# Attention pass rebuilt on 64-token chunks, with running state sums per chunk, a two-step software pipeline and fixed TensorE order

A Trainium2 kernel in Tile, reviewed for correctness before it was run.

## The reference

~~~python
import numpy as np
import jax
import jax.numpy as jnp
def _softmax(x, axis=-1):
    return jax.nn.softmax(x, axis=axis)
def _gelu(x):
    return jax.nn.gelu(x, approximate=True)
def _silu(x):
    return jax.nn.silu(x)
def _sigmoid(x):
    return jax.nn.sigmoid(x)
def _layernorm(x, axis=-1, eps=1e-05):
    m = jnp.mean(x, axis=axis, keepdims=True)
    v = jnp.var(x, axis=axis, keepdims=True)
    return (x - m) / jnp.sqrt(v + eps)
def _scatter_add(tgt, idx, src, axis=0):
    return tgt.at[idx].add(src)
def _segment_sum(src, seg, n):
    return jax.ops.segment_sum(src, seg, n)
kernel_name = 'mk_hybrid_d1_jaxref_r4_f2905c'
def setup_inputs(seed: int=0):
    np.random.seed(seed)
    _w = jnp.asarray
    def _L0_attn_a_setup():
        import jax, jax.numpy as jnp
        import numpy as np
        DIM = 256
        EPS = 1e-12
        def _rmsnorm(x, gamma):
            norm = jnp.sqrt(jnp.sum(x * x, axis=-1, keepdims=True))
            scale = jnp.asarray(np.sqrt(x.shape[-1]), x.dtype)
            return x / jnp.maximum(norm, EPS) * scale * gamma
        key = jax.random.key(seed)
        k1, k2, k3 = jax.random.split(key, 3)
        b, n, d = (2, 1024, DIM)
        x = jax.random.normal(k1, (b, n, d), dtype=jnp.float32)
        w_qkva = jax.random.normal(k2, (3 * d, d), dtype=jnp.float32) * (1.0 / np.sqrt(d))
        gamma = jnp.ones((d,), dtype=jnp.float32)
        return {'x': x, 'gamma': gamma, 'w_qkva': w_qkva}
    _L0_attn_a_in = _L0_attn_a_setup()
    def _L0_attn_b_setup():
        import jax, jax.numpy as jnp
        import numpy as np
        B, T, D = (2, 512, 256)
        H, DK, DV = (16, 64, 64)
        def _hla(x, W_q, W_k, W_v, W_o):
            b, t, _ = x.shape
            q = (x @ W_q).reshape(b, t, H, DK).transpose(1, 0, 2, 3)
            k = (x @ W_k).reshape(b, t, H, DK).transpose(1, 0, 2, 3)
            v = (x @ W_v).reshape(b, t, H, DV).transpose(1, 0, 2, 3)
            S_K0 = jnp.zeros((b, H, DK, DK), x.dtype)
            C_QV0 = jnp.zeros((b, H, DK, DV), x.dtype)
            G0 = jnp.zeros((b, H, DK, DV), x.dtype)
            def step(carry, qkv):
                S_K, C_QV, G = carry
                q_t, k_t, v_t = qkv
                k_C = jnp.einsum('bhk,bhkv->bhv', k_t, C_QV)
                G = G + k_t[..., :, None] * k_C[..., None, :]
                S_K = S_K + k_t[..., :, None] * k_t[..., None, :]
                C_QV = C_QV + q_t[..., :, None] * v_t[..., None, :]
                S_C = jnp.einsum('bhkj,bhjv->bhkv', S_K, C_QV)
                o_t = jnp.einsum('bhk,bhkv->bhv', q_t, S_C - G)
                return ((S_K, C_QV, G), o_t)
            _, outs = jax.lax.scan(step, (S_K0, C_QV0, G0), (q, k, v))
            out = outs.transpose(1, 0, 2, 3).reshape(b, t, H * DV)
            return out @ W_o
        key = jax.random.key(seed)
        ks = jax.random.split(key, 5)
        scale = 0.1 * (6.0 / (D + D)) ** 0.5
        return {'x': jax.random.normal(ks[0], (B, T, D), dtype=jnp.float32), 'W_q': jax.random.normal(ks[1], (D, H * DK), dtype=jnp.float32) * scale, 'W_k': jax.random.normal(ks[2], (D, H * DK), dtype=jnp.float32) * scale, 'W_v': jax.random.normal(ks[3], (D, H * DV), dtype=jnp.float32) * scale, 'W_o': jax.random.normal(ks[4], (H * DV, D), dtype=jnp.float32) * scale}
    _L0_attn_b_in = _L0_attn_b_setup()
    def _L0_ffn_setup():
        import jax, jax.numpy as jnp
        import numpy as np
        EMB = 256
        FF = 4 * EMB
        def _ternary(w):
            scale = jnp.maximum(jnp.mean(jnp.abs(w)), 1e-08)
            w_t = jnp.clip(jnp.round(w / scale), -1.0, 1.0)
            return w + jax.lax.stop_gradient(w_t - w)
        key = jax.random.key(seed)
        kx, k1, k2, kb1, kb2 = jax.random.split(key, 5)
        x = jax.random.normal(kx, (4, 512, EMB), dtype=jnp.float32)
        lim1 = 1.0 / np.sqrt(EMB)
        lim2 = 1.0 / np.sqrt(FF)
        W1 = jax.random.uniform(k1, (FF, EMB), jnp.float32, -lim1, lim1)
        b1 = jax.random.uniform(kb1, (FF,), jnp.float32, -lim1, lim1)
        W2 = jax.random.uniform(k2, (EMB, FF), jnp.float32, -lim2, lim2)
        b2 = jax.random.uniform(kb2, (EMB,), jnp.float32, -lim2, lim2)
        return {'x': x, 'W1': W1, 'b1': b1, 'W2': W2, 'b2': b2}
    _L0_ffn_in = _L0_ffn_setup()
    _d = {'L0_attn_a_x': _L0_attn_a_in['x'], 'L0_attn_a_gamma': _L0_attn_a_in['gamma'], 'L0_attn_a_w_qkva': _L0_attn_a_in['w_qkva'], 'L0_attn_b_W_q': _L0_attn_b_in['W_q'], 'L0_attn_b_W_k': _L0_attn_b_in['W_k'], 'L0_attn_b_W_v': _L0_attn_b_in['W_v'], 'L0_attn_b_W_o': _L0_attn_b_in['W_o'], 'L0_ffn_W1': _L0_ffn_in['W1'], 'L0_ffn_b1': _L0_ffn_in['b1'], 'L0_ffn_W2': _L0_ffn_in['W2'], 'L0_ffn_b2': _L0_ffn_in['b2']}
    _x0 = _d['L0_attn_a_x']
    _d['L0_attn_a_x'] = jax.random.normal(jax.random.fold_in(jax.random.key(seed), 1), (2, 2048, 256), dtype=_x0.dtype)
    del _x0
    return _d
def reference(L0_attn_a_x, L0_attn_a_gamma, L0_attn_a_w_qkva, L0_attn_b_W_q, L0_attn_b_W_k, L0_attn_b_W_v, L0_attn_b_W_o, L0_ffn_W1, L0_ffn_b1, L0_ffn_W2, L0_ffn_b2):
    def _L0_attn_a_ref(x, gamma, w_qkva):
        import jax, jax.numpy as jnp
        import numpy as np
        DIM = 256
        EPS = 1e-12
        def _rmsnorm(x, gamma):
            norm = jnp.sqrt(jnp.sum(x * x, axis=-1, keepdims=True))
            scale = jnp.asarray(np.sqrt(x.shape[-1]), x.dtype)
            return x / jnp.maximum(norm, EPS) * scale * gamma
        d = x.shape[-1]
        xn = _rmsnorm(x, gamma)
        qkva = jnp.einsum('bnd,ed->bne', xn, w_qkva)
        q, kv, a = (qkva[..., :d], qkva[..., d:2 * d], qkva[..., 2 * d:])
        a = jax.nn.sigmoid(a)
        def binary_operator(e_i, e_j):
            a_i, kv_i = e_i
            a_j, kv_j = e_j
            return (a_j * a_i, a_j * kv_i + kv_j)
        _, kv_scan = jax.lax.associative_scan(binary_operator, (a, kv), axis=1)
        return q * kv_scan
    def _L0_attn_b_ref(x, W_q, W_k, W_v, W_o):
        import jax, jax.numpy as jnp
        import numpy as np
        B, T, D = (2, 512, 256)
        H, DK, DV = (16, 64, 64)
        def _hla(x, W_q, W_k, W_v, W_o):
            b, t, _ = x.shape
            q = (x @ W_q).reshape(b, t, H, DK).transpose(1, 0, 2, 3)
            k = (x @ W_k).reshape(b, t, H, DK).transpose(1, 0, 2, 3)
            v = (x @ W_v).reshape(b, t, H, DV).transpose(1, 0, 2, 3)
            S_K0 = jnp.zeros((b, H, DK, DK), x.dtype)
            C_QV0 = jnp.zeros((b, H, DK, DV), x.dtype)
            G0 = jnp.zeros((b, H, DK, DV), x.dtype)
            def step(carry, qkv):
                S_K, C_QV, G = carry
                q_t, k_t, v_t = qkv
                k_C = jnp.einsum('bhk,bhkv->bhv', k_t, C_QV)
                G = G + k_t[..., :, None] * k_C[..., None, :]
                S_K = S_K + k_t[..., :, None] * k_t[..., None, :]
                C_QV = C_QV + q_t[..., :, None] * v_t[..., None, :]
                S_C = jnp.einsum('bhkj,bhjv->bhkv', S_K, C_QV)
                o_t = jnp.einsum('bhk,bhkv->bhv', q_t, S_C - G)
                return ((S_K, C_QV, G), o_t)
            _, outs = jax.lax.scan(step, (S_K0, C_QV0, G0), (q, k, v))
            out = outs.transpose(1, 0, 2, 3).reshape(b, t, H * DV)
            return out @ W_o
        return _hla(x, W_q, W_k, W_v, W_o)
    def _L0_ffn_ref(x, W1, b1, W2, b2):
        import jax, jax.numpy as jnp
        import numpy as np
        EMB = 256
        FF = 4 * EMB
        def _ternary(w):
            scale = jnp.maximum(jnp.mean(jnp.abs(w)), 1e-08)
            w_t = jnp.clip(jnp.round(w / scale), -1.0, 1.0)
            return w + jax.lax.stop_gradient(w_t - w)
        h = jnp.einsum('bsd,fd->bsf', x, _ternary(W1)) + b1
        h = jax.nn.gelu(h, approximate=False)
        out = jnp.einsum('bsf,df->bsd', h, _ternary(W2)) + b2
        return out
    x = L0_attn_a_x
    x = x + _L0_attn_a_ref(_layernorm(x, axis=-1), L0_attn_a_gamma, L0_attn_a_w_qkva)
    x = x + _L0_ffn_ref(_layernorm(x, axis=-1), L0_ffn_W1, L0_ffn_b1, L0_ffn_W2, L0_ffn_b2)
    x = x + _L0_attn_b_ref(_layernorm(x, axis=-1), L0_attn_b_W_q, L0_attn_b_W_k, L0_attn_b_W_v, L0_attn_b_W_o)
    x = x + _L0_ffn_ref(_layernorm(x, axis=-1), L0_ffn_W1, L0_ffn_b1, L0_ffn_W2, L0_ffn_b2)
    return x
_drawn_inputs = setup_inputs
def setup_inputs(seed=0):
    import zlib
    import numpy as np
    out = dict(_drawn_inputs(seed))
    spreads = {'L0_attn_a_gamma': (1.0, 0.2)}
    factors = {'L0_ffn_b1': 8.0, 'L0_ffn_b2': 200.0}
    for name, (base, spread) in spreads.items():
        noise = np.random.default_rng([zlib.crc32(name.encode()), seed]).standard_normal(out[name].shape)
        drawn = base * np.exp(spread * noise) if base else spread * noise
        out[name] = jnp.asarray(drawn.astype(out[name].dtype))
    for name, factor in factors.items():
        out[name] = (out[name] * factor).astype(out[name].dtype)
    return out
~~~

## The kernel before

This version passed the check below.

~~~python
from contextlib import ExitStack
import concourse.bass as bass
import concourse.tile as tile
from concourse import mybir
from concourse.masks import make_identity, make_upper_triangular
from concourse._compat import with_exitstack
FP = mybir.dt.float32
AF = mybir.ActivationFunctionType
ALU = mybir.AluOpType
AX = mybir.AxisListType
P = 128
B, T, D = 2, 2048, 256
ND = D // P
FF = 4 * D
NF = FF // P
H, DK = 16, 64
NPR = H * DK // P
NCH = B * T // P
CPB = T // P
BC = 4
BT = BC * P
NBLK = T // BT
HC = 2
HT = HC * P
LN_EPS = 1e-5
RMS_EPS = 1e-12
@with_exitstack
def tile_hybrid_kernel(
    ctx: ExitStack,
    tc: tile.TileContext,
    x: bass.AP,
    gamma: bass.AP,
    wqkva_t: bass.AP,
    w_q: bass.AP,
    w_k: bass.AP,
    w_v: bass.AP,
    w_o: bass.AP,
    w1_t: bass.AP,
    b1: bass.AP,
    w2_t: bass.AP,
    b2: bass.AP,
    out: bass.AP,
):
    nc = tc.nc
    xf = x.rearrange("b t d -> (b t) d")
    of = out.rearrange("b t d -> (b t) d")
    const = ctx.enter_context(tc.tile_pool(name="const", bufs=1))
    psum = ctx.enter_context(tc.tile_pool(name="psum", bufs=8, space=bass.MemoryType.PSUM))
    def bank(shape, name):
        return psum.tile(shape, FP, tag="ps", name=name)
    x_sb = const.tile([P, NCH, D], FP, name="x_sb")
    wqkva = const.tile([P, ND, 3 * D], FP, name="wqkva")
    gam = const.tile([P, ND], FP, name="gam")
    b1_sb = const.tile([P, NF], FP, name="b1_sb")
    b2_sb = const.tile([P, D], FP, name="b2_sb")
    w1 = const.tile([P, ND, FF], FP, name="w1")
    w2 = const.tile([P, NF, D], FP, name="w2")
    wq = const.tile([P, ND, H * DK], FP, name="wq")
    wk = const.tile([P, ND, H * DK], FP, name="wk")
    wv = const.tile([P, ND, H * DK], FP, name="wv")
    wo = const.tile([P, NPR, D], FP, name="wo")
    blocks = [b * CPB + k * BC for k in range(NBLK) for b in range(B)]
    def rows(ap, g0, n):
        return ap[g0 * P : (g0 + n) * P, :].rearrange("(c p) d -> p c d", p=P)
    for g0 in blocks:
        nc.sync.dma_start(out=x_sb[:, g0 : g0 + BC, :], in_=rows(xf, g0, BC))
    nc.gpsimd.dma_start(out=wqkva, in_=wqkva_t.rearrange("(c p) e -> p c e", p=P))
    nc.gpsimd.dma_start(out=gam, in_=gamma)
    nc.gpsimd.dma_start(out=w1, in_=w1_t.rearrange("(c p) e -> p c e", p=P))
    nc.gpsimd.dma_start(out=w2, in_=w2_t.rearrange("(c p) e -> p c e", p=P))
    nc.gpsimd.dma_start(out=b1_sb, in_=b1)
    nc.gpsimd.dma_start(out=b2_sb, in_=b2.partition_broadcast(P))
    for w_sb, w_in in ((wq, w_q), (wk, w_k), (wv, w_v), (wo, w_o)):
        nc.gpsimd.dma_start(out=w_sb, in_=w_in.rearrange("(c p) e -> p c e", p=P))
    ident = const.tile([P, P], FP, name="ident")
    make_identity(nc, ident)
    mask = const.tile([P, P], FP, name="mask")
    make_upper_triangular(nc, mask, val=1.0, diag=False)
    nc.gpsimd.affine_select(
        out=mask, in_=mask, compare_op=ALU.not_equal, fill=1.0, base=0,
        pattern=[[-1, P]], channel_multiplier=1,
    )
    ones = const.tile([P, P], FP, name="ones")
    nc.vector.memset(ones, 1.0)
    mhalf = const.tile([P, BC], FP, name="mhalf")
    nc.gpsimd.memset(mhalf, -0.5)
    def normed(pool, g0, n, rms=False):
        st = pool.tile([P, n, 6], FP, tag="st", name=f"st{g0}")
        mv = pool.tile([P, n, 2], FP, tag="mv", name=f"mv{g0}")
        rs = pool.tile([P, n], FP, tag="rs", name=f"rs{g0}")
        for c in range(n):
            nc.vector.bn_stats(st[:, c, :], x_sb[:, g0 + c, :])
            nc.vector.bn_aggr(mv[:, c, :], st[:, c, :])
        var = mv[:, :, 1]
        nc.gpsimd.tensor_scalar_add(rs, var, LN_EPS)
        nc.gpsimd.tensor_tensor(rs, rs, mhalf[:, :n], ALU.pow)
        if rms:
            ss = pool.tile([P, n], FP, tag="ss", name=f"ss{g0}")
            nc.gpsimd.tensor_tensor(ss, var, rs, ALU.mult)
            nc.gpsimd.tensor_tensor(ss, ss, rs, ALU.mult)
            nc.gpsimd.tensor_scalar(ss, ss, float(D), RMS_EPS * RMS_EPS, ALU.mult, ALU.max)
            nc.gpsimd.tensor_tensor(ss, ss, mhalf[:, :n], ALU.pow)
            nc.gpsimd.tensor_scalar_mul(ss, ss, float(D) ** 0.5)
            nc.gpsimd.tensor_tensor(rs, rs, ss, ALU.mult)
        xn = pool.tile([P, n, D], FP, tag="xn", name=f"xn{g0}")
        for c in range(n):
            nc.vector.tensor_scalar(
                xn[:, c, :], x_sb[:, g0 + c, :], mv[:, c, 0:1], rs[:, c : c + 1],
                ALU.subtract, ALU.mult,
            )
        xnT = pool.tile([P, ND, n * P], FP, tag="xnT", name=f"xnT{g0}")
        for d in range(ND):
            pt = bank([P, n * P], f"pt{g0}_{d}")
            for c in range(n):
                nc.tensor.transpose(
                    pt[:, c * P : (c + 1) * P], xn[:, c, d * P : (d + 1) * P], ident
                )
            if rms:
                nc.scalar.activation(xnT[:, d, :], pt, AF.Copy, scale=gam[:, d : d + 1])
            else:
                nc.scalar.copy(xnT[:, d, :], pt)
        return xnT
    def ternary(pool, w, name):
        wf = w.rearrange("p c e -> p (c e)")
        n = wf.shape[1]
        part = pool.tile([P, n // 64], FP, tag="part", name=f"part_{name}")
        nc.vector.tensor_reduce(
            part, wf.rearrange("p (a e) -> p a e", e=64), AX.X, ALU.add, apply_absolute_value=True
        )
        tot = pool.tile([P, 1], FP, tag="tot", name=f"tot_{name}")
        nc.vector.tensor_reduce(tot, part, AX.X, ALU.add)
        pm = bank([P, 1], f"pm_{name}")
        nc.tensor.matmul(pm, lhsT=ones, rhs=tot, start=True, stop=True)
        hs = pool.tile([P, 1], FP, tag="hs", name=f"hs_{name}")
        nc.vector.tensor_scalar(hs, pm, 1.0 / (P * n), 1e-8, ALU.mult, ALU.max)
        nc.vector.tensor_scalar_mul(hs, hs, 0.5)
        nhs = pool.tile([P, 1], FP, tag="nhs", name=f"nhs_{name}")
        nc.vector.tensor_scalar_mul(nhs, hs, -1.0)
        t = pool.tile([P, n], FP, tag="t", name=f"t_{name}")
        nc.vector.tensor_scalar(t, wf, hs, None, ALU.is_gt)
        nc.vector.scalar_tensor_tensor(t, wf, nhs, t, ALU.is_lt, ALU.subtract)
        nc.vector.tensor_tensor(t, wf, t, ALU.add)
        nc.vector.tensor_tensor(wf, wf, t, ALU.subtract)
    def scan_block(pool, g0, last):
        xnT = normed(pool, g0, BC, rms=True)
        for e in range(ND):
            ps = []
            for part in (2, 1, 0):
                pq = bank([P, BT], f"pq{g0}_{e}_{part}")
                col = part * D + e * P
                for d in range(ND):
                    nc.tensor.matmul(
                        pq, lhsT=wqkva[:, d, col : col + P], rhs=xnT[:, d, :],
                        start=(d == 0), stop=(d == ND - 1),
                    )
                ps.append(pq)
            pa, pkv, pq = ps
            a = pool.tile([P, BT], FP, tag="a", name=f"a{g0}_{e}")
            nc.scalar.activation(a, pa, AF.Sigmoid)
            sc = pool.tile([P, BT], FP, tag="sc", bufs=6, name=f"sc{g0}_{e}")
            before = last.get(e)
            nc.vector.tensor_tensor_scan(
                sc, a, pkv, 0.0 if before is None else before[:, BT - 1 : BT], ALU.mult, ALU.add
            )
            last[e] = sc
            y = pool.tile([P, BT], FP, tag="y", name=f"y{g0}_{e}")
            nc.vector.tensor_tensor(y, sc, pq, ALU.mult)
            py = bank([P, BC, P], f"py{g0}_{e}")
            for c in range(BC):
                nc.tensor.transpose(py[:, c, :], y[:, c * P : (c + 1) * P], ident)
            xs = x_sb[:, g0 : g0 + BC, e * P : (e + 1) * P]
            nc.vector.tensor_tensor(xs, xs, py, ALU.add)
    def ffn_block(pool, g0, store):
        xnT = normed(pool, g0, BC)
        hT = pool.tile([P, NF, BT], FP, tag="hT", name=f"hT{g0}")
        for f in range(NF):
            ph = bank([P, BT], f"ph{g0}_{f}")
            for d in range(ND):
                nc.tensor.matmul(
                    ph, lhsT=w1[:, d, f * P : (f + 1) * P], rhs=xnT[:, d, :],
                    start=(d == 0), stop=(d == ND - 1),
                )
            nc.scalar.activation(hT[:, f, :], ph, AF.Gelu, bias=b1_sb[:, f : f + 1])
        for c in range(0, BC, 2):
            po = bank([P, 2, D], f"po{g0}_{c}")
            for j in range(2):
                for f in range(NF):
                    nc.tensor.matmul(
                        po[:, j, :], lhsT=hT[:, f, (c + j) * P : (c + j + 1) * P], rhs=w2[:, f, :],
                        start=(f == 0), stop=(f == NF - 1),
                    )
            ob = pool.tile([P, 2, D], FP, tag="ob", name=f"ob{g0}_{c}")
            nc.vector.tensor_tensor(
                ob, po, b2_sb.unsqueeze(1).to_broadcast([P, 2, D]), ALU.add
            )
            xs = x_sb[:, g0 + c : g0 + c + 2, :]
            nc.gpsimd.tensor_tensor(xs, xs, ob, ALU.add)
        if store:
            nc.sync.dma_start(out=rows(of, g0, BC), in_=x_sb[:, g0 : g0 + BC, :])
    def attention(pool, state):
        s_bd, m_bd = [], []
        for b in range(B):
            for lst, nm in ((s_bd, "s"), (m_bd, "m")):
                t = state.tile([P, NPR, P], FP, name=f"{nm}_bd{b}")
                nc.gpsimd.memset(t, 0.0)
                lst.append(t)
        cur = {}
        def project(b, c):
            if c % HC == 0:
                xnT = normed(pool, b * CPB + c, HC)
                qT = pool.tile([P, NPR, HT], FP, tag="qT", bufs=3, name=f"qT{b}_{c}")
                for p0 in range(0, NPR, 2):
                    pq = bank([P, 2, HT], f"hq{b}_{c}_{p0}")
                    for j in range(2):
                        for d in range(ND):
                            nc.tensor.matmul(
                                pq[:, j, :], lhsT=wq[:, d, (p0 + j) * P : (p0 + j + 1) * P],
                                rhs=xnT[:, d, :], start=(d == 0), stop=(d == ND - 1),
                            )
                    nc.scalar.copy(qT[:, p0 : p0 + 2, :], pq)
                cur[b] = xnT, qT
            xnT, qT = cur[b]
            o = (c % HC) * P
            kN = pool.tile([P, H * DK], FP, tag="kN", name=f"kN{b}_{c}")
            vN = pool.tile([P, H * DK], FP, tag="vN", name=f"vN{b}_{c}")
            for w, t, nm in ((wk, kN, "k"), (wv, vN, "v")):
                for h in range(2):
                    pk = bank([P, 512], f"h{nm}{b}_{c}_{h}")
                    for d in range(ND):
                        nc.tensor.matmul(
                            pk, lhsT=xnT[:, d, o : o + P], rhs=w[:, d, h * 512 : (h + 1) * 512],
                            start=(d == 0), stop=(d == ND - 1),
                        )
                    nc.scalar.copy(t[:, h * 512 : (h + 1) * 512], pk)
            return qT[:, :, o : o + P], kN, vN
        def transposed(kN, b, c):
            kT = pool.tile([P, NPR, P], FP, tag="kT", name=f"kT{b}_{c}")
            for g in range(2):
                pk = bank([P, 4, P], f"hkT{b}_{c}_{g}")
                for j in range(4):
                    p = 4 * g + j
                    nc.tensor.transpose(pk[:, j, :], kN[:, p * P : (p + 1) * P], ident)
                nc.vector.tensor_copy(kT[:, 4 * g : 4 * g + 4, :], pk)
            return kT
        mask4 = mask.unsqueeze(1).to_broadcast([P, 4, P])
        def products(lT, g, qT, tag, name):
            pm = pool.tile([P, 2, 4, P], FP, tag=tag, name=name)
            banks = [bank([P, 4, P], f"{name}_{h}") for h in range(2)]
            for j in range(4):
                for half in range(2):
                    for h in range(2):
                        r = slice(h * DK, (h + 1) * DK)
                        o = slice(half * DK, (half + 1) * DK)
                        nc.tensor.matmul(
                            banks[h][o, j, :], lhsT=lT[r, j, o], rhs=qT[r, 4 * g + j, :],
                            start=True, stop=True,
                        )
            for h in range(2):
                nc.vector.tensor_tensor(pm[:, h], banks[h], mask4, ALU.mult)
            return pm
        def apply(pm, g, nat, bd, qT, first, tag, name):
            po = bank([P, 4, P], name + "p")
            for j in range(4):
                p = 4 * g + j
                if not first:
                    nc.tensor.matmul(
                        po[:, j, :], lhsT=bd[:, p, :], rhs=qT[:, p, :], start=True, stop=False
                    )
                for h in range(2):
                    nc.tensor.matmul(
                        po[h * DK : (h + 1) * DK, j, :],
                        lhsT=nat[:, p * P + h * DK : p * P + (h + 1) * DK], rhs=pm[:, h, j, :],
                        start=first, stop=True,
                    )
            res = pool.tile([P, 4, P], FP, tag=tag, bufs=4, name=name)
            nc.scalar.copy(res, po)
            return res
        def update(bd, left, right, name):
            pd = bank([P, NPR, DK], name)
            for p in range(NPR):
                for h in range(2):
                    cols = slice(p * P + h * DK, p * P + (h + 1) * DK)
                    nc.tensor.matmul(
                        pd[h * DK : (h + 1) * DK, p, :], lhsT=left[:, cols], rhs=right[:, cols],
                        start=True, stop=True,
                    )
            for h in range(2):
                r = slice(h * DK, (h + 1) * DK)
                nc.vector.tensor_tensor(bd[r, :, r], bd[r, :, r], pd[r], ALU.add)
        steps = [(b, c) for c in range(CPB) for b in range(B)]
        now = project(*steps[0])
        kT = transposed(now[1], *steps[0])
        for i, (b, c) in enumerate(steps):
            qT, kN, vN = now
            first, final = c == 0, c == CPB - 1
            ahead = steps[i + 1] if i + 1 < len(steps) else None
            nm = f"{b}_{c}"
            p1 = [products(kT[:, 4 * g : 4 * g + 4, :], g, qT, "p1", f"p1_{nm}_{g}") for g in range(2)]
            uT = [apply(p1[g], g, kN, s_bd[b], qT, first, "uT", f"uT{nm}_{g}") for g in range(2)]
            if not final:
                update(s_bd[b], kN, kN, f"ds{nm}")
            if ahead:
                now = project(*ahead)
            p2 = [products(uT[g], g, qT, "p2", f"p2_{nm}_{g}") for g in range(2)]
            if not final:
                uN = pool.tile([P, H * DK], FP, tag="uN", name=f"uN{nm}")
                for g in range(2):
                    pu = bank([P, 4, P], f"hu{nm}_{g}")
                    for j in range(4):
                        nc.tensor.transpose(pu[:, j, :], uT[g][:, j, :], ident)
                    nc.vector.tensor_copy(
                        uN[:, g * 512 : (g + 1) * 512], pu.rearrange("p a e -> p (a e)")
                    )
            if ahead:
                kT = transposed(now[1], *ahead)
            oT = [apply(p2[g], g, vN, m_bd[b], qT, first, "oT", f"oT{nm}_{g}") for g in range(2)]
            if not final:
                update(m_bd[b], uN, vN, f"dm{nm}")
            py = bank([P, D], f"hy{nm}")
            for p in range(NPR):
                nc.tensor.matmul(
                    py, lhsT=oT[p // 4][:, p % 4, :], rhs=wo[:, p, :],
                    start=(p == 0), stop=(p == NPR - 1),
                )
            xs = x_sb[:, b * CPB + c, :]
            nc.vector.tensor_tensor(xs, xs, py, ALU.add)
    with tc.tile_pool(name="scan", bufs=2) as scan_pool, tc.tile_pool(name="ffn1", bufs=2) as ffn_pool:
        last = [{} for _ in range(B)]
        with tc.tile_pool(name="tern", bufs=2) as tern_pool:
            for i, g0 in enumerate(blocks):
                scan_block(scan_pool, g0, last[g0 // CPB])
                if i == 0:
                    ternary(tern_pool, w1, "w1")
                if i == 1:
                    ternary(tern_pool, w2, "w2")
        for g0 in blocks:
            ffn_block(ffn_pool, g0, store=False)
    with tc.tile_pool(name="attn", bufs=2) as attn_pool, tc.tile_pool(name="state", bufs=1) as state_pool:
        attention(attn_pool, state_pool)
    with tc.tile_pool(name="ffn2", bufs=2) as ffn_pool:
        for g0 in blocks:
            ffn_block(ffn_pool, g0, store=True)
def kernel(**inputs):
    import numpy as _np
    import concourse.bacc as _bacc
    import concourse.tile as _tile
    from concourse import mybir as _mybir
    from concourse.bass_utils import run_bass_kernel_spmd as _run
    def given(name):
        return _np.asarray(inputs[name])
    laid_out = {
        "x": given("L0_attn_a_x"),
        "gamma": given("L0_attn_a_gamma").reshape(ND, P).T,
        "wqkva_t": given("L0_attn_a_w_qkva").T,
        "w_q": given("L0_attn_b_W_q"),
        "w_k": given("L0_attn_b_W_k"),
        "w_v": given("L0_attn_b_W_v"),
        "w_o": given("L0_attn_b_W_o"),
        "w1_t": given("L0_ffn_W1").T,
        "b1": given("L0_ffn_b1").reshape(NF, P).T,
        "w2_t": given("L0_ffn_W2").T,
        "b2": given("L0_ffn_b2"),
    }
    nc = _bacc.Bacc("TRN2", target_bir_lowering=False, num_devices=1)
    arrays, args = {}, []
    for name, a in laid_out.items():
        a = _np.ascontiguousarray(a)
        arrays[f"in_{name}_dram"] = a
        args.append(nc.dram_tensor(f"in_{name}_dram", a.shape, _mybir.dt.from_np(a.dtype), kind="ExternalInput").ap())
    out = nc.dram_tensor("out_0_dram", (B, T, D), _mybir.dt.float32, kind="ExternalOutput").ap()
    with _tile.TileContext(nc) as tc:
        tile_hybrid_kernel(tc, *args, out)
    r = _run(nc, [arrays], core_ids=[0])
    return r.results[0]["out_0_dram"]
~~~

## The change

The attention pass now treats each 128-token step as two 64-token chunks. Masked products are then only 64×64, and the running sums S and M are kept as compact [P, NPR, 64] tiles with a new tile per chunk. The state contribution (`inter`) and the in-chunk contribution (`intra`) accumulate into the same PSUM banks at different times. The second half of step s-1 is interleaved with the first half of step s and the projections of step s+1. TensorE is held to program order with `tc.manual_schedule(engines={mybir.EngineType.PE})`, so that the hand-made interleave survives scheduling.

~~~diff
--- before.py
+++ after.py
@@ -19,8 +19,9 @@
 CPB = T // P
 BC = 4
 BT = BC * P
 NBLK = T // BT
+CH = 64
 HC = 2
 HT = HC * P
 LN_EPS = 1e-5
 RMS_EPS = 1e-12
@@ -79,8 +80,12 @@
     nc.gpsimd.affine_select(
         out=mask, in_=mask, compare_op=ALU.not_equal, fill=1.0, base=0,
         pattern=[[-1, P]], channel_multiplier=1,
     )
+    mask2 = const.tile([P, CH], FP, name="mask2")
+    for c in range(2):
+        r = slice(c * CH, (c + 1) * CH)
+        nc.gpsimd.tensor_copy(mask2[r, :], mask[r, r])
     ones = const.tile([P, P], FP, name="ones")
     nc.vector.memset(ones, 1.0)
     mhalf = const.tile([P, BC], FP, name="mhalf")
     nc.gpsimd.memset(mhalf, -0.5)
@@ -197,134 +202,180 @@
             nc.gpsimd.tensor_tensor(xs, xs, ob, ALU.add)
         if store:
             nc.sync.dma_start(out=rows(of, g0, BC), in_=x_sb[:, g0 : g0 + BC, :])
     def attention(pool, state):
-        s_bd, m_bd = [], []
-        for b in range(B):
-            for lst, nm in ((s_bd, "s"), (m_bd, "m")):
-                t = state.tile([P, NPR, P], FP, name=f"{nm}_bd{b}")
-                nc.gpsimd.memset(t, 0.0)
-                lst.append(t)
+        halves = [slice(0, CH), slice(CH, P)]
+        def feats(h, p):
+            return slice(p * P + h * DK, p * P + (h + 1) * DK)
+        steps = [(b, n) for n in range(CPB) for b in range(B)]
+        d = [dict() for _ in steps]
+        before = {}
         cur = {}
-        def project(b, c):
-            if c % HC == 0:
-                xnT = normed(pool, b * CPB + c, HC)
-                qT = pool.tile([P, NPR, HT], FP, tag="qT", bufs=3, name=f"qT{b}_{c}")
+        def norm(s):
+            b, n = steps[s]
+            if n % HC == 0:
+                cur[b] = normed(pool, b * CPB + n, HC)
+            d[s]["xnT"] = cur[b]
+            d[s]["o"] = (n % HC) * P
+        def project_q(s):
+            b, n = steps[s]
+            if n % HC == 0:
+                xnT = d[s]["xnT"]
+                qT = pool.tile([P, NPR, HT], FP, tag="qT", bufs=2, name=f"qT{b}_{n}")
                 for p0 in range(0, NPR, 2):
-                    pq = bank([P, 2, HT], f"hq{b}_{c}_{p0}")
+                    pq = bank([P, 2, HT], f"hq{b}_{n}_{p0}")
                     for j in range(2):
-                        for d in range(ND):
+                        for e in range(ND):
                             nc.tensor.matmul(
-                                pq[:, j, :], lhsT=wq[:, d, (p0 + j) * P : (p0 + j + 1) * P],
-                                rhs=xnT[:, d, :], start=(d == 0), stop=(d == ND - 1),
+                                pq[:, j, :], lhsT=wq[:, e, (p0 + j) * P : (p0 + j + 1) * P],
+                                rhs=xnT[:, e, :], start=(e == 0), stop=(e == ND - 1),
                             )
                     nc.scalar.copy(qT[:, p0 : p0 + 2, :], pq)
-                cur[b] = xnT, qT
-            xnT, qT = cur[b]
-            o = (c % HC) * P
-            kN = pool.tile([P, H * DK], FP, tag="kN", name=f"kN{b}_{c}")
-            vN = pool.tile([P, H * DK], FP, tag="vN", name=f"vN{b}_{c}")
-            for w, t, nm in ((wk, kN, "k"), (wv, vN, "v")):
-                for h in range(2):
-                    pk = bank([P, 512], f"h{nm}{b}_{c}_{h}")
-                    for d in range(ND):
+                cur[b, "q"] = qT
+            o = d[s]["o"]
+            d[s]["qT"] = cur[b, "q"][:, :, o : o + P]
+        def project(s, w, nm):
+            b, n = steps[s]
+            o = d[s]["o"]
+            t = pool.tile([P, H * DK], FP, tag=nm, name=f"{nm}{b}_{n}")
+            for h in range(2):
+                pk = bank([P, 512], f"h{nm}{b}_{n}_{h}")
+                for e in range(ND):
+                    nc.tensor.matmul(
+                        pk, lhsT=d[s]["xnT"][:, e, o : o + P], rhs=w[:, e, h * 512 : (h + 1) * 512],
+                        start=(e == 0), stop=(e == ND - 1),
+                    )
+                nc.scalar.copy(t[:, h * 512 : (h + 1) * 512], pk)
+            d[s][nm] = t
+        def turned(src, s, nm):
+            b, n = steps[s]
+            t = pool.tile([P, NPR, P], FP, tag=nm, name=f"{nm}{b}_{n}")
+            for g in range(2):
+                pt = bank([P, 4, P], f"h{nm}{b}_{n}_{g}")
+                for j in range(4):
+                    nc.tensor.transpose(pt[:, j, :], src(4 * g + j), ident)
+                nc.vector.tensor_copy(t[:, 4 * g : 4 * g + 4, :], pt)
+            d[s][nm] = t
+        mask8 = mask2.unsqueeze(1).to_broadcast([P, NPR, CH])
+        def products(s, left, nm):
+            b, n = steps[s]
+            banks = [bank([P, NPR, CH], f"h{nm}{b}_{n}_{h}") for h in range(2)]
+            for p in range(NPR):
+                for c in range(2):
+                    for h in range(2):
                         nc.tensor.matmul(
-                            pk, lhsT=xnT[:, d, o : o + P], rhs=w[:, d, h * 512 : (h + 1) * 512],
-                            start=(d == 0), stop=(d == ND - 1),
+                            banks[h][halves[c], p, :], lhsT=d[s][left][halves[h], p, halves[c]],
+                            rhs=d[s]["qT"][halves[h], p, halves[c]], start=True, stop=True,
                         )
-                    nc.scalar.copy(t[:, h * 512 : (h + 1) * 512], pk)
-            return qT[:, :, o : o + P], kN, vN
-        def transposed(kN, b, c):
-            kT = pool.tile([P, NPR, P], FP, tag="kT", name=f"kT{b}_{c}")
-            for g in range(2):
-                pk = bank([P, 4, P], f"hkT{b}_{c}_{g}")
-                for j in range(4):
-                    p = 4 * g + j
-                    nc.tensor.transpose(pk[:, j, :], kN[:, p * P : (p + 1) * P], ident)
-                nc.vector.tensor_copy(kT[:, 4 * g : 4 * g + 4, :], pk)
-            return kT
-        mask4 = mask.unsqueeze(1).to_broadcast([P, 4, P])
-        def products(lT, g, qT, tag, name):
-            pm = pool.tile([P, 2, 4, P], FP, tag=tag, name=name)
-            banks = [bank([P, 4, P], f"{name}_{h}") for h in range(2)]
-            for j in range(4):
-                for half in range(2):
+            d[s][nm] = []
+            for h in range(2):
+                pm = pool.tile([P, NPR, CH], FP, tag=f"{nm}{h}", name=f"{nm}{b}_{n}_{h}")
+                nc.vector.tensor_tensor(pm, banks[h], mask8, ALU.mult)
+                d[s][nm].append(pm)
+        def inter(s, sums, nm):
+            b, n = steps[s]
+            banks = [bank([P, NPR, CH], f"h{nm}{b}_{n}_{c}") for c in range(2)]
+            for c in range(2):
+                if d[s][sums][c] is None:
+                    continue
+                for p in range(NPR):
                     for h in range(2):
-                        r = slice(h * DK, (h + 1) * DK)
-                        o = slice(half * DK, (half + 1) * DK)
                         nc.tensor.matmul(
-                            banks[h][o, j, :], lhsT=lT[r, j, o], rhs=qT[r, 4 * g + j, :],
-                            start=True, stop=True,
+                            banks[c][halves[h], p, :], lhsT=d[s][sums][c][halves[h], p, :],
+                            rhs=d[s]["qT"][halves[h], p, halves[c]],
+                            start=(p == 0), stop=False, skip_group_check=True,
                         )
-            for h in range(2):
-                nc.vector.tensor_tensor(pm[:, h], banks[h], mask4, ALU.mult)
-            return pm
-        def apply(pm, g, nat, bd, qT, first, tag, name):
-            po = bank([P, 4, P], name + "p")
-            for j in range(4):
-                p = 4 * g + j
-                if not first:
-                    nc.tensor.matmul(
-                        po[:, j, :], lhsT=bd[:, p, :], rhs=qT[:, p, :], start=True, stop=False
-                    )
-                for h in range(2):
-                    nc.tensor.matmul(
-                        po[h * DK : (h + 1) * DK, j, :],
-                        lhsT=nat[:, p * P + h * DK : p * P + (h + 1) * DK], rhs=pm[:, h, j, :],
-                        start=first, stop=True,
-                    )
-            res = pool.tile([P, 4, P], FP, tag=tag, bufs=4, name=name)
-            nc.scalar.copy(res, po)
-            return res
-        def update(bd, left, right, name):
-            pd = bank([P, NPR, DK], name)
+            d[s][nm + "b"] = banks
+        def intra(s, sums, nat, pm, nm):
+            b, n = steps[s]
+            banks = d[s][nm + "b"]
             for p in range(NPR):
-                for h in range(2):
-                    cols = slice(p * P + h * DK, p * P + (h + 1) * DK)
-                    nc.tensor.matmul(
-                        pd[h * DK : (h + 1) * DK, p, :], lhsT=left[:, cols], rhs=right[:, cols],
-                        start=True, stop=True,
-                    )
-            for h in range(2):
-                r = slice(h * DK, (h + 1) * DK)
-                nc.vector.tensor_tensor(bd[r, :, r], bd[r, :, r], pd[r], ALU.add)
-        steps = [(b, c) for c in range(CPB) for b in range(B)]
-        now = project(*steps[0])
-        kT = transposed(now[1], *steps[0])
-        for i, (b, c) in enumerate(steps):
-            qT, kN, vN = now
-            first, final = c == 0, c == CPB - 1
-            ahead = steps[i + 1] if i + 1 < len(steps) else None
-            nm = f"{b}_{c}"
-            p1 = [products(kT[:, 4 * g : 4 * g + 4, :], g, qT, "p1", f"p1_{nm}_{g}") for g in range(2)]
-            uT = [apply(p1[g], g, kN, s_bd[b], qT, first, "uT", f"uT{nm}_{g}") for g in range(2)]
-            if not final:
-                update(s_bd[b], kN, kN, f"ds{nm}")
-            if ahead:
-                now = project(*ahead)
-            p2 = [products(uT[g], g, qT, "p2", f"p2_{nm}_{g}") for g in range(2)]
-            if not final:
-                uN = pool.tile([P, H * DK], FP, tag="uN", name=f"uN{nm}")
-                for g in range(2):
-                    pu = bank([P, 4, P], f"hu{nm}_{g}")
-                    for j in range(4):
-                        nc.tensor.transpose(pu[:, j, :], uT[g][:, j, :], ident)
-                    nc.vector.tensor_copy(
-                        uN[:, g * 512 : (g + 1) * 512], pu.rearrange("p a e -> p (a e)")
-                    )
-            if ahead:
-                kT = transposed(now[1], *ahead)
-            oT = [apply(p2[g], g, vN, m_bd[b], qT, first, "oT", f"oT{nm}_{g}") for g in range(2)]
-            if not final:
-                update(m_bd[b], uN, vN, f"dm{nm}")
-            py = bank([P, D], f"hy{nm}")
+                for c in range(2):
+                    for h in range(2):
+                        nc.tensor.matmul(
+                            banks[c][halves[h], p, :], lhsT=d[s][nat][halves[c], feats(h, p)],
+                            rhs=d[s][pm][h][halves[c], p, :],
+                            start=(d[s][sums][c] is None and p == 0), stop=True,
+                            skip_group_check=True,
+                        )
+            t = pool.tile([P, NPR, P], FP, tag=nm, name=f"{nm}{b}_{n}")
+            for c in range(2):
+                nc.scalar.copy(t[:, :, halves[c]], banks[c])
+            d[s][nm] = t
+        def update(s, left, right, sums):
+            b, n = steps[s]
+            prev = before.get((b, sums))
+            last = n == CPB - 1
+            banks = [bank([P, NPR, DK], f"h{sums}{b}_{n}_{c}") for c in range(1 if last else 2)]
+            for p in range(NPR):
+                for c in range(len(banks)):
+                    for h in range(2):
+                        nc.tensor.matmul(
+                            banks[c][halves[h], p, :], lhsT=d[s][left][halves[c], feats(h, p)],
+                            rhs=d[s][right][halves[c], feats(h, p)], start=True, stop=True,
+                        )
+            d[s][sums] = [prev]
+            for c in range(len(banks)):
+                t = state.tile([P, NPR, DK], FP, tag=f"{sums}{b}", bufs=3, name=f"{sums}{b}_{n}_{c}")
+                if prev is None:
+                    nc.vector.tensor_copy(t, banks[c])
+                else:
+                    nc.vector.tensor_tensor(t, prev, banks[c], ALU.add)
+                d[s][sums].append(t)
+                prev = t
+            before[b, sums] = prev
+        def outward(s):
+            b, n = steps[s]
+            py = bank([P, D], f"hy{b}_{n}")
             for p in range(NPR):
                 nc.tensor.matmul(
-                    py, lhsT=oT[p // 4][:, p % 4, :], rhs=wo[:, p, :],
+                    py, lhsT=d[s]["oT"][:, p, :], rhs=wo[:, p, :],
                     start=(p == 0), stop=(p == NPR - 1),
                 )
-            xs = x_sb[:, b * CPB + c, :]
+            xs = x_sb[:, b * CPB + n, :]
             nc.vector.tensor_tensor(xs, xs, py, ALU.add)
+        def keys(s):
+            kN = d[s]["kN"]
+            turned(lambda p: kN[:, p * P : (p + 1) * P], s, "kT")
+        norm(0)
+        norm(1)
+        project(0, wk, "kN")
+        project_q(0)
+        project(0, wv, "vN")
+        keys(0)
+        update(0, "kN", "kN", "S")
+        for s in range(len(steps) + 1):
+            here, past, ahead = s < len(steps), s > 0, s + 1 < len(steps)
+            if past:
+                uN = d[s - 1]["uN"].rearrange("p a e -> p (a e)")
+                d[s - 1]["uN"] = uN
+                update(s - 1, "uN", "vN", "M")
+            if here:
+                inter(s, "S", "uT")
+                products(s, "kT", "p1")
+            if past:
+                inter(s - 1, "M", "oT")
+                products(s - 1, "uT", "p2")
+            if s + 2 < len(steps):
+                norm(s + 2)
+            if ahead:
+                project(s + 1, wk, "kN")
+                project_q(s + 1)
+            if here:
+                intra(s, "S", "kN", "p1", "uT")
+            if past:
+                intra(s - 1, "M", "vN", "p2", "oT")
+            if ahead:
+                update(s + 1, "kN", "kN", "S")
+            if ahead:
+                project(s + 1, wv, "vN")
+                keys(s + 1)
+            if here:
+                uT = d[s]["uT"]
+                turned(lambda p: uT[:, p, :], s, "uN")
+            if past:
+                outward(s - 1)
+                d[s - 1].clear()
     with tc.tile_pool(name="scan", bufs=2) as scan_pool, tc.tile_pool(name="ffn1", bufs=2) as ffn_pool:
         last = [{} for _ in range(B)]
         with tc.tile_pool(name="tern", bufs=2) as tern_pool:
             for i, g0 in enumerate(blocks):
@@ -335,9 +386,10 @@
                     ternary(tern_pool, w2, "w2")
         for g0 in blocks:
             ffn_block(ffn_pool, g0, store=False)
     with tc.tile_pool(name="attn", bufs=2) as attn_pool, tc.tile_pool(name="state", bufs=1) as state_pool:
-        attention(attn_pool, state_pool)
+        with tc.manual_schedule(engines={mybir.EngineType.PE}):
+            attention(attn_pool, state_pool)
     with tc.tile_pool(name="ffn2", bufs=2) as ffn_pool:
         for g0 in blocks:
             ffn_block(ffn_pool, g0, store=True)
 def kernel(**inputs):
~~~

## The check

The check is the build for the chip, then a run in the instruction-level simulator with its race detector on. The run must end, and the outputs must be finite and agree with the reference within bounds. The ways it can end:

A. it passes
B. a data race: two accesses to the same memory (SBUF, PSUM or DRAM) that nothing orders
C. a semaphore race: a wait that different increments can meet, or an increment or clear that is not ordered with a wait and can change what the wait sees
D. deadlock or hang: instructions wait on each other for ever, whether the build finds the cycle, the simulator stops, or the run times out
E. NaN or inf turns up in an output or on the way
F. wrong values: finite, but they differ from the reference by more than the check allows
G. a read of memory that was never written or still holds another tile's data, or an access out of bounds
H. the build refuses the kernel: no space, an operand or instruction that the hardware rules do not allow, or a check of the builder such as low-precision accumulation
I. the chip stops the program with an error

## The review, before the run

**PSUM accumulation (least trusted).** `inter` writes `banks[c][halves[h], p, :]` with `start=(p == 0), stop=False`. `intra` later adds to the same bytes with `start` false, unless no state exists.
- The Trainium skill's PSUM page says a starting matmul clears the written bits of the whole 2 KiB bank on the quadrants it writes. A later non-starting matmul overwrites where the bit is clear and adds where it is set.
- For each h, p=0 clears 64 partitions (two quadrants) of the bank. p=1..7 then overwrite, and `intra` adds. h=0 and h=1 cover disjoint quadrants, so neither clears the other.
- A start on every p would have wiped earlier sums; the code avoids that.
- For the first chunk, `d[s][sums][c] is None and p == 0` starts the bank in `intra` instead. All eight p and both halves are written before the copy.
- This relies on the simulator modelling those bits by partition, and on `skip_group_check=True` silencing the group check. The old kernel never exercised the idiom.

**Row tiles.** `products` writes bank h from row half h, and `update` writes bank c from row half c. In `inter`, quadrant half h comes from row half h; in `intra`, bank c comes from row half c. Different row halves meet in one bank only across `inter` and `intra`, if each quadrant is taken by itself. At least the 32 `p2` or `p1` product matmuls and a mask multiply lie between those two.

**PSUM slots, eight banks.** `inter(s)` and `inter(s-1)` hold 2 + 2 banks until their `intra`. The other users (`products`, transposes, projections, `update`, `outward`) are each freed by one VectorE or ScalarE operation. Four banks therefore rotate, even through `project_q`, which writes four. With slots taken from a free pool there is no cycle. A strict rotation would stall, because a later bank would reuse a held one.

**SBUF slots under fixed TensorE order.** Each reuse needs a reader that comes earlier on TensorE.
- `qT` (bufs=2): `project_q(4)` in trip 3 needs the tile of steps 0 and 2. Its last reader is `products(2, "uT", "p2")`, earlier in trip 3.
- `xnT`: `norm(4)` in trip 2 needs the tile last read by `project(2, wv)` in trip 1.
- `kN(s+1)` needs `kN(s-1)`, last read by `intra(s-1)` in trip s-1.
- `vN(s+1)` is written after `intra(s-1, "M", "vN", ...)` of the same trip.
- State (bufs=3): `update(s+1)` needs two free slots. The old `prev` and first sum were last read by `inter(s-1)` in trip s-1.
- `uT`, `uN`, `oT`, `kT`, `p1` and `p2` each need at most two live tiles.

**Space.** Old attention pools: 96 + 16 KiB. New: 88 + 24 KiB. The total is equal, plus 256 bytes for `mask2`. About 201 KiB per partition is used, against about 208 usable. `[P, NPR, CH]` fp32 is exactly one bank.

**Algebra.** `products` gives left_j·q_i with j on partitions. `mask2[r, :]` takes the diagonal block of the inclusive upper mask, which is correct. `d[s][sums]` is `[prev, prev + chunk 0, ...]`, so `inter` gives chunk 1 the sum including chunk 0. M is Σ u vᵀ and `inter` contracts over u, as the old code did. The final step makes only one new sum, and only indices 0 and 1 are read.

**Edges.** 32 steps; trip 32 runs only the `past` branches, and `ahead` and `norm(s + 2)` are guarded. `d[s - 1].clear()` follows the last use. `norm` reads a token block before `outward` of that block writes `x_sb`; Tile tracks both.

**Operands.** Matmul operands share partition base 0 or 64, as in the old `products`. VectorE has at most one PSUM input. The GpSimd mask copies stay in their own partitions. Everything remains fp32.

**Residual risk.** Acceptance of `manual_schedule`, and how the simulator treats a non-starting matmul onto bytes this tile has not yet written.

Chances: A 71%, B 3%, C 1%, D 8%, E 3%, F 5%, G 4%, H 4%, I 1%.

Forecast: A

## The result

The version passed the check. It also gave the right result on a Trainium2 chip.

## An earlier try

An earlier version of this change failed with a data race:

~~~text
PsumBankConflict: PSUM bank conflict (core 0): PE WRITE(huT0_0_1_1809) and the earlier PE WRITE(huT0_0_1_1809) both use PSUM bank 2, partitions 0-31, and nothing orders them: the earlier instruction is PE instruction #793 and engine PE is only synchronized with PE instructions through #778. PSUM collision: two Tensor Engine matmuls from different row tiles (stationary operands at SBUF partitions 0 and 64, tiling mode 64x64) write the same PSUM bank quadrant (partitions 0-63 and 0-63) without ordering. The PE array runs different row tiles of one tiling mode concurrently; on trn2 this is NRT er
Prior Instruction I-1824 :  PE Matmult out=[dt.float32@huT0_0_1_1809_set+448:[[512, 64], [1, 64]]] in=[dt.float32@qT0_0_1685_set+1856:[[2048, 64], [1, 64]], dt.float32@S0_0_0_1766_set+448:[[512, 64], [1, 64]]] start_tensor_calc=False stop_tensor_calc=False tile_size=(64, 64) tile_position=(0, 0) 
Current Instruction I-1862 :  PE Matmult out=[dt.float32@huT0_0_1_1809_set:[[512, 64], [1, 64]]] in=[dt.float32@p10_0_0_1804_set+32768:[[512, 64], [1, 64]], dt.float32@kN0_0_1676_set+65536:[[1024, 64], [1, 64]]] start_tensor_calc=False stop_tensor_calc=True tile_size=(64, 64) tile_position=(64, 0) 
[cut]
~~~

From that version to this one:

~~~diff
--- before.py
+++ after.py
@@ -350,13 +350,11 @@
                 d[s - 1]["uN"] = uN
                 update(s - 1, "uN", "vN", "M")
             if here:
+                inter(s, "S", "uT")
                 products(s, "kT", "p1")
             if past:
+                inter(s - 1, "M", "oT")
                 products(s - 1, "uT", "p2")
-            if here:
-                inter(s, "S", "uT")
-            if past:
-                inter(s - 1, "M", "oT")
             if s + 2 < len(steps):
                 norm(s + 2)
             if ahead:
~~~

## Which parts matter

Each of these was run through the same check:

- the change without its part at lines 201 to 327 (from `s_bd, m_bd = [], []`) of the kernel before: passed the check

## Why

**Two row tiles in one bank quadrant.** This is the place that broke the earlier try.
- `inter` writes `banks[c][halves[h], p, :]` with stationary rows `halves[h]`.
- `intra` writes the same bytes with stationary rows `halves[c]`.
- Where c and h differ, the two writes come from different row tiles of one 64x64 tiling. They need a wait between them, not only program order.

In this version the order is `inter(s, "S", "uT")`, `products(s, "kT", "p1")`, later `intra(s, "S", "kN", "p1", "uT")`. The chain runs as follows:
- `intra` reads `rhs=d[s][pm][h][halves[c], p, :]`.
- VectorE writes that tile in `nc.vector.tensor_tensor(pm, banks[h], mask8, ALU.mult)`.
- That multiply waits for product matmuls that TensorE issues after `inter`.

A wait on `pm` therefore also covers the `inter` matmuls. The pair `inter(s - 1, "M", "oT")` and `products(s - 1, "uT", "p2")` has the same chain.

The earlier try issued `products` first, so the same wait reached only to a point before `inter`. The message can be counted out for s = 0. The prior write has offset 448, which is p = 7, with h = 0 and c = 1. Chunk 0 is skipped because its sum is `None`, so this is the fifteenth `inter` matmul.

If it is #793, the first is #779, and the last product matmul directly before it is #778. That is exactly where the tool says TensorE was synchronized: "only synchronized with PE instructions through #778". The conflicting write is `intra`'s c = 1, h = 0, p = 0, at tile position (64, 0). The 20 matmuls of `project(1, wk, "kN")` and `project_q(1)` between the two did not count as ordering. The only edit from that try to this one moves the two `inter` calls, and this one passes.

**Accumulation bits.** `inter` starts only at `start=(p == 0)`. `intra` starts only where `d[s][sums][c] is None and p == 0`. The Trainium skill's PSUM page says a start clears the bits of the whole bank on the quadrants written, and a later non-starting matmul overwrites where the bit is clear. Here p = 0 clears, p = 1 to 7 overwrite and set, and `intra` adds. The two values of h lie in disjoint quadrants. A start at every p would leave the column blocks of p = 0 to 6 with their bits clear, and `intra` would overwrite the state part there (not run).

**State sums.** `update` appends new tiles with `bufs=3` and keeps `[prev, ...]`. The next update of the same sum, two steps later in `steps`, needs two free slots. The old `prev` and first sum were last read by that batch's previous `inter`, which comes earlier on TensorE. With two slots, one live sum and two new ones would not fit before `inter` reads them (not run).

**PSUM slots.** The `inter` and `products` calls of each inner trip ask for 2 + 2 `inter` banks and 2 + 2 product banks, eight for these four calls. The product banks are freed by the mask multiplies, so the projections can follow. The run ended, so no cycle exists.

**The other parts.** The change with the old attention body kept, so with `mask2` and `manual_schedule` but without the rewrite, also passed. Together, the wrapper and the new mask, which nothing reads there, do no harm to the old body.

**Not settled.** The new body without `manual_schedule` was not run. What the builder would say without `skip_group_check=True` was not run. Nothing shown tells whether the earlier try had faults beyond the first one reported.

## On a chip

The result states that this version was right on a Trainium2 chip, so nothing is left open for that run. The earlier order has no chip run shown; the Trainium skill's PSUM page says that writes from different row tiles into one bank and quadrant raised error 1004 at four or more fp32 columns per matmul, with silently wrong sums at one or two.

## The review in hindsight

The forecast was right. The deciding step was "Different row halves meet in one bank only across `inter` and `intra`", together with the mask multiply that lies between them. That named the very pair of writes the earlier try failed on.

The reason given is true but incomplete. "At least the 32 `p2` or `p1` product matmuls and a mask multiply lie between those two" holds for this version, but it does not say that the order comes from the multiply waiting on those product matmuls. Matmuls in between are not enough by themselves: the twenty projection matmuls between the two writes in the earlier try ordered nothing for the detector.

What orders them is that `intra` reads `pm`, and that the products feeding `pm` are issued after `inter`. The review did not state this dependence on call order. It placed the least trust in the accumulation bits, while the more fragile spot was the order of two adjacent calls. The slot and reuse counts agree with the pass.

## What to carry to other kernels

When matmuls from different row halves accumulate into one PSUM bank and quadrant, look for a wait that covers the first group before the second begins; matmuls in between are not such a wait. Follow the operand the second group waits on back to its TensorE producer, and check that this producer is issued after the first group. Moving one call past another can break that chain without changing any operand or shape in the code.
